# A change to a kernel

A Trainium2 kernel in raw Bass. Each change is traced through the code before it is run; then its result is given, and at the end why.

## The inputs

From the reference program:

~~~python
kernel_name = 'mk_lm_tower_d1_tok_ids1024_r4_0212c5'
~~~

The reference program's inputs, by name, type and shape:

~~~text
x: int32 [64, 128]
L0_tok_level_emb: float32 [32, 256]
L0_attn_Wq: float32 [256, 256]
L0_attn_Wkv: float32 [512, 256]
L0_attn_Wproj: float32 [256, 256]
L0_attn_bproj: float32 [256]
L0_ffn_gate_w: float32 [8, 256]
L0_ffn_gate_b: float32 [8]
L0_ffn_expert_w: float32 [8, 256, 256]
L0_ffn_expert_b: float32 [8, 256]
~~~

## The kernel

This version passes the check below. Parts that the changes do not touch are left out, as marked.

~~~python
from contextlib import ExitStack
import concourse.bass as bass
from concourse import mybir
F32, F32R, BF16 = mybir.dt.float32, mybir.dt.float32r, mybir.dt.bfloat16
I8, I16, I32 = mybir.dt.int8, mybir.dt.int16, mybir.dt.int32
ALU = mybir.AluOpType
ACT = mybir.ActivationFunctionType
AX = mybir.AxisListType
B, N, C = 64, 128, 256
L, H, D = 32, 16, 16
E, K = 8, 2
SCALE_EMB, EPS = 0.15, 1e-5
OPEN, CLOSE = (40, 91, 123), (41, 93, 125)
QF = 16.0
LB = 8
NBLK = L // LB
NT = 4
G = B // NT
KC = C // 128
H4 = H // 4
PARTS = 3
PAIR = NT // 2
PAIRS = G // 2
YT = E // 2
SLOTS = NT * YT
LAG = 8
def layer_kernel(nc, x, emb, wqT, wkT, wvT, wpT, bproj, gwT, gb, ew, eb, out, lev_dram):
    ctx = ExitStack()
    with ctx:
        def sb(name, shape, dt=F32):
            return ctx.enter_context(nc.sbuf_tensor(name, shape, dt))
        def sem(name):
            return ctx.enter_context(nc.semaphore(name))
        part_i = sb("part_i", [128, 1], I32)
        part_bits = sb("part_bits", [128, 6], I32)
        part_f = sb("part_f", [128, 6])
        lev8_i = sb("lev8_i", [128, 1], I32)
        lev8 = sb("lev8", [128, 1])
        lev32 = sb("lev32", [128, 1])
        col = sb("col", [128, 128])
        lower = sb("lower", [128, E, E], BF16)
        ident = sb("ident", [128, 128], BF16)
        identF = sb("identF", [128, 128])
        is_low = sb("is_low", [24, 1])
        quarter = sb("quarter", [128, 4], BF16)
        rep = sb("rep", [128, 4, L], BF16)
        mask_q = sb("mask_q", [128, 8, LB])
        sel = sb("sel", [64, LB, G], F32R)
        sel_h = sb("sel_h", [128, H, L], BF16)
        mask_l = sb("mask_l", [128, LB, B], BF16)
        zeros = sb("zeros", [64, 2 * N])
        warm_up = sb("warm_up", [128, 512], BF16)
        ones = sb("ones", [128, 1], BF16)
        mhalf = sb("mhalf", [128, 1])
        tick = sb("tick", [1, 1])
        tok = sb("tok", [B, N], I32)
# ... lines 57 to 66 left out
        ews = sb("ews", [128, 2, KC, 2 * C])
        ewh = sb("ewh", [128, YT, KC, 2 * C], F32R)
        ewl = sb("ewl", [128, YT, KC, 2 * C], F32R)
# ... lines 70 to 138 left out
                             .rearrange("p (g l j) -> p g l j", g=NT, l=L) for i in range(2))
        bank = [ctx.enter_context(nc.psum_tensor(f"bank{i}", [128, 512], F32)) for i in range(8)]
        ps_xqT = bank[0][:, 0:KC * L // 2].bitcast(BF16).rearrange("p (k l) -> p k l", k=KC)
        ps_qk = bank[1][:, 0:2 * KC * L].rearrange("p (w k l) -> p w k l", w=2, k=KC)
        ps_v = bank[2][:, 0:C]
        ps_levT = bank[3][:, 0:B // 2].bitcast(BF16)
        ps_cnt = bank[4][:, 0:G]
        ps_deep = bank[5][0:1, 0:1]
        ps_cntT = bank[6][:, 0:B]
        ps_s = bank[0][:, 0:H * LB].rearrange("p (h l) -> p h l", h=H)
        ps_sum = bank[1][:, 0:B]
        ps_den = [bank[4 + i][:, :].rearrange("p (g l j) -> p g l j", g=NT, l=LB) for i in range(H4)]
        ps_z = [bank[2], bank[3]]
        ps_h = [bank[0], bank[1]]
        ps_xnT = [bank[4 + t][:, 0:C].rearrange("p (k r) -> p k r", k=KC) for t in range(NT)]
        ps_lg = bank[3][:, 0:NT * 2 * E].rearrange("p (t a e) -> p t a e", t=NT, a=2)
        ps_lgh = bank[2][:, 0:NT * 2 * E].rearrange("p (t a e) -> p t a e", t=NT, a=2)
        ps_gT = bank[3][0:3 * E, :]
        ps_y = [bank[i] for i in (4, 5, 2)]
        ps_o = [bank[6], bank[7]]
        tok_in, emb_in, bp_in = sem("tok_in"), sem("emb_in"), sem("bp_in")
        w_in = {n: sem(f"w{n}_in") for n in "kqvp"}
        gw_in, gb_in, eb_in = sem("gw_in"), sem("gb_in"), sem("eb_in")
        ew_in = [sem(f"ew_in{n}") for n in range(YT)]
        lev_out, levB_in = sem("lev_out"), sem("levB_in")
        rows_in = [sem(f"rows_in{g}") for g in range(NT)]
        stored = sem("stored")
        part_ready, col_ready, pool_s = sem("part_ready"), sem("col_ready"), sem("pool_s")
        table_ready = sem("table_ready")
        rs1_ready, ewl_ready, rs2_ready = sem("rs1_ready"), sem("ewl_ready"), sem("rs2_ready")
        hb_sum, hb_low = sem("hb_sum"), sem("hb_low")
        dve_s = sem("dve_s")
        ident_ready, lev_ready, flag_ready = sem("ident_ready"), sem("lev_ready"), sem("flag_ready")
        levT_ready, onehot_ready = sem("levT_ready"), sem("onehot_ready")
        cnt_ready, cntT_ready = sem("cnt_ready"), sem("cntT_ready")
        row_high, row_mid, row_low = sem("row_high"), sem("row_mid"), sem("row_low")
        rest_ready = sem("rest_ready")
        h0_ready, ve1_ready, xq_ready = sem("h0_ready"), sem("ve1_ready"), sem("xq_ready")
        xqT_ready, kT_ready, v_ready = sem("xqT_ready"), sem("kT_ready"), sem("v_ready")
# ... lines 178 to 186 left out
        dve_staged = sem("dve_staged")
        w8_ready, wb_ready, cnt16_ready = sem("w8_ready"), sem("wb_ready"), sem("cnt16_ready")
        e_ready, own_ready, ewh_ready = sem("e_ready"), sem("own_ready"), sem("ewh_ready")
        hb_high, gwh_ready = sem("hb_high"), sem("gwh_ready")
        z8_ready, xh_ready, exg_ready = sem("z8_ready"), sem("xh_ready"), sem("exg_ready")
        gateT_ready, act_staged, h1_ready = sem("gateT_ready"), sem("act_staged"), sem("h1_ready")
        q8k8_ready, v8_ready = sem("q8k8_ready"), sem("v8_ready")
        centred = sem("centred")
        xqT_ps, qk_ps, v_ps, levT_ps, cnt_ps, deep_ps = (sem(n) for n in (
            "xqT_ps", "qk_ps", "v_ps", "levT_ps", "cnt_ps", "deep_ps"))
        cntT_ps, sum_ps = sem("cntT_ps"), sem("sum_ps")
        s_ps, den_ps, z_ps, h1_ps, xnT_ps = (sem(n) for n in ("s_ps", "den_ps", "z_ps", "h1_ps", "xnT_ps"))
        lgh_ps, lg_ps, gT_ps, bias_ps, y_ps, o_ps = (sem(n) for n in (
            "lgh_ps", "lg_ps", "gT_ps", "bias_ps", "y_ps", "o_ps"))
        W_ORDER = "kqvp"
        w_dram = {"k": wkT, "q": wqT, "v": wvT, "p": wpT}
        OUT_CHUNK = 4
        def by_act(n):
            g, q = divmod(n, PAIRS)
            return YT * g + q // 2 + LAG < SLOTS or q % 2 == 0
        def act_pairs(n):
            return sum(by_act(m) for m in range(n))
        DVE_FIRST = NT * PAIRS - act_pairs(NT * PAIRS)
        STORES_PER_PASS = B // OUT_CHUNK
        def order(t):
            return (0, 2, 4, 1, 3, 5, 6, 7) if t == 0 else range(E)
        def sum_of(t, e):
            i = order(t).index(e)
            return 0 if i == 1 and t == 0 else i % 2
        def reads_to(s):
            t, n = divmod(s, YT)
            return E * t + 1 + max(order(t).index(e) for e in (2 * n, 2 * n + 1))
        def y_bank(s):
            return (ps_y + ps_o)[s] if s < 5 else ps_y[(s - 5) % 3]
        block = ctx.enter_context(nc.Block())
        @block.sync
        def _(sp):
# ... lines 224 to 232 left out
            for n in range(2):
                sp.dma_start(ews[:, n, :, :], ew[:, n]).then_inc(ew_in[n], 16)
            sp.wait_ge(lev_ready, 1)
            sp.dma_start(lev_dram, lev[:, :]).then_inc(lev_out, 16)
# ... lines 237 to 241 left out
            for n in range(2, YT):
                sp.wait_ge(ewl_ready, KC * (n - 1))
                sp.dma_start(ews[:, n % 2, :, :], ew[:, n]).then_inc(ew_in[n], 16)
            def relayout(blk, g):
                for part, ready in enumerate((row_high, row_mid, row_low)):
                    sp.wait_ge(ready, NT * blk + g + 1)
                    at = 32 * g + LB * part
                    sp.dma_start(rows[at:at + LB, :, :], row3[g % 2][:, part, :]).then_inc(rows_in[g], 16)
            def first_store():
                for i in range(2):
                    sp.wait_ge(act_staged, i + 1)
                    sp.dma_start(out[2 * i:2 * i + 2].rearrange("b n c -> n b c"), stage[:, 2 * i:2 * i + 2, :])\
                        .then_inc(stored, 16)
            def store(g, chunks, staged=True):
                for c in chunks:
                    b0 = G * g + OUT_CHUNK * c
                    if staged:
                        n = PAIRS * g + OUT_CHUNK // 2 * (c + 1)
                        sp.wait_ge(act_staged, act_pairs(n))
                        if n > act_pairs(n):
                            sp.wait_ge(dve_staged, n - act_pairs(n))
                    sp.dma_start(out[b0:b0 + OUT_CHUNK].rearrange("b n c -> n b c"),
                                 stage[:, b0:b0 + OUT_CHUNK, :]).then_inc(stored, 16)
            CHUNKS = G // OUT_CHUNK
# ... lines 266 to 277 left out
            with sp.If(more > 0):
# ... lines 279 to 282 left out
                for g in range(NT):
                    store(g, range(CHUNKS), staged=False)
                sp.wait_ge(stored, 16 * (2 * STORES_PER_PASS + 1))
            sp.wait_ge(stored, 16 * (STORES_PER_PASS + 1))
        @block.gpsimd
        def _(pool):
            p = nc.gpsimd
            p.iota(part_i[:, :], pattern=[[0, 1]], base=0, channel_multiplier=1).then_inc(part_ready, 1)
            p.iota(col[:, :], pattern=[[1, 128]], base=0, channel_multiplier=0,
                   allow_small_or_imprecise_dtypes=True).then_inc(col_ready, 1)
            p.memset(mhalf[:, :], -0.5).then_inc(pool_s, 1)
            p.iota(lev_table[:, :, :, :], pattern=[[0, NT], [1, L], [0, G]], base=0, channel_multiplier=0,
                   allow_small_or_imprecise_dtypes=True).then_inc(table_ready, 1)
            pool.wait_ge(pool_s, 1)
            pool.wait_ge(ve1_ready, 1)
            p.tensor_tensor(rs1[:, :], ve1[:, :], mhalf[0:L, :], ALU.pow).then_inc(rs1_ready, 1)
            pool.wait_ge(rs1_ready, 1)
            pool.wait_ge(bp_in, 16)
            p.tensor_tensor(hb[:, :], h0[:, :], bp2[:, :], ALU.add).then_inc(hb_sum, 1)
            pool.wait_ge(hb_high, 1)
            p.tensor_tensor(hbp[32:64, :], hb[32:64, :], hbp[32:64, :].bitcast(F32), ALU.subtract).then_inc(hb_low, 1)
            pool.wait_ge(hb_low, 1)
            def low_weights(n):
                pool.wait_ge(ewh_ready, n + 1)
                for k in range(KC):
                    p.tensor_tensor(ewl[:, n, k, :], ews[:, n % 2, k, :], ewh[:, n, k, :].bitcast(F32), ALU.subtract)\
                        .then_inc(ewl_ready, 1)
            for n in range(YT - 1):
                low_weights(n)
            def one_block(blk):
                for i in range(PAIR):
                    pool.wait_ge(ve2_ready, PAIR * blk + i + 1)
                    p.tensor_tensor(rs2[:, 2 * i:2 * i + 2], ve2[:, 2 * i:2 * i + 2], mhalf[:, :].broadcast_to([128, 2]),
                                    ALU.pow).then_inc(rs2_ready, 1)
                if isinstance(blk, int):
                    low_weights(YT - 1)
            one_block(0)
            pool.wait_ge(deep_ready, 1)
            more = pool.value_load(deep[0:1, 0:1], min_val=0, max_val=B)
            with pool.If(more > 0):
                with pool.Fori(1, NBLK) as blk:
                    one_block(blk)
                pool.wait_ge(rs2_ready, PAIR * NBLK)
            pool.wait_ge(rs2_ready, PAIR)
        @block.scalar
        def _(act):
            a = nc.scalar
            act.dma_start(emb2[:, :], emb.rearrange("(a l) c -> a l c", a=1).broadcast_to([2, L, C]))\
                .then_inc(emb_in, 16)
            def quantise(n):
                w = W_ORDER[n]
                act.wait_ge(w_in[w], 16)
                a.activation(w_8[w][:, :, :], w_f[w][:, :, :], ACT.Copy, scale=QF).then_inc(w8_ready, 1)
                act.wait_ge(w8_ready, n + 1)
                a.activation(w_b[w][:, :, :], w_8[w][:, :, :], ACT.Copy, scale=1 / QF).then_inc(wb_ready, 1)
            def high_weights(n):
                act.wait_ge(ew_in[n], 16)
                a.activation(ewh[:, n, :, :], ews[:, n % 2, :, :], ACT.Copy).then_inc(ewh_ready, 1)
            quantise(0)
            quantise(1)
            quantise(2)
            act.wait_ge(hb_sum, 1)
            a.activation(hbp[:, :], hb[:, :], ACT.Copy).then_inc(hb_high, 1)
            act.wait_ge(qk_ps, 1)
            a.activation(q8[:, :, :], ps_qk[:, 0], ACT.Copy, scale=QF).then_inc(q8k8_ready, 1)
            a.activation(k8[:, :, :], ps_qk[:, 1], ACT.Copy, scale=QF).then_inc(q8k8_ready, 1)
            act.wait_ge(q8k8_ready, 2)
            a.activation(kT4[:, :, :, :], k8[:, :, :].rearrange("p k (a l) -> p k a l", a=1)
                         .broadcast_to([128, KC, 4, L]), ACT.Copy, scale=1 / QF).then_inc(kT_ready, 1)
            act.wait_ge(v_ps, 1)
            a.activation(v8[:, :], ps_v, ACT.Copy, scale=QF).then_inc(v8_ready, 1)
            def one_block(blk):
                first = isinstance(blk, int)
                act.wait_ge(s8_ready, blk + 1)
                a.activation(ex[:, :, :], s8[0:L, :, :], ACT.Exp, scale=1 / QF).then_inc(e_ready, 1)
                a.activation(exh[:, :, :], s8[0:L, :, :], ACT.Exp, scale=1 / QF).then_inc(e_ready, 1)
                if first:
                    act.wait_ge(cntT_ps, 1)
                    a.activation(cnt16[:, :], ps_cntT[0:L, :], ACT.Copy, scale=1 / QF).then_inc(cnt16_ready, 1)
                for i in range(4):
                    own = s8[32 * i:32 * i + 32, :, :].rearrange("p (a b) l -> p a b l", a=H4)[:, :, i, :]
                    a.activation(ex_own[32 * i:32 * i + 32, :, :], own, ACT.Exp, scale=1 / QF).then_inc(own_ready, 1)
                if first:
                    high_weights(0)
                    quantise(3)
                if first:
                    act.wait_ge(gw_in, 16)
                    a.activation(gw2[:, :, 0, :], gw[:, :, :], ACT.Copy).then_inc(gwh_ready, 1)
                    high_weights(1)
                    high_weights(2)
                for k, cols in ((0, slice(0, 512)), (1, slice(0, 256)), (1, slice(256, 512))):
                    act.wait_ge(z_ps, KC * blk + k + 1)
                    a.activation(z8[:, k, cols], ps_z[k][:, cols], ACT.Copy, scale=1 / QF).then_inc(z8_ready, 1)
                if first:
                    high_weights(YT - 1)
                for t in range(NT):
                    act.wait_ge(nmean_ready, PAIR * blk + t // 2 + 1)
                    a.activation(xc[t], ps_h[t // 2][:, C * (t % 2):C * (t % 2) + C], ACT.Identity,
                                 bias=nmean[:, t:t + 1]).then_inc(centred, 1)
                for t in range(NT):
                    act.wait_ge(xnT_ps, NT * blk + t + 1)
                    a.activation(xh[:, t, :, :], ps_xnT[t], ACT.Copy).then_inc(xh_ready, 1)
                act.wait_ge(top_ready, blk + 1)
                a.activation(exg[:, :, :], lgm[:, :, :], ACT.Exp).then_inc(exg_ready, 1)
                act.wait_ge(gT_ps, blk + 1)
                for i in range(PAIR):
                    a.activation(gateT[:, 256 * i:256 * i + 256], ps_gT[:, 256 * i:256 * i + 256], ACT.Copy)\
                        .then_inc(gateT_ready, 1)
                for t in range(NT):
                    act.wait_ge(bias_ps, PAIR * blk + t // 2 + 1)
                    a.activation(h1[t], ps_h[t // 2][:, C * (t % 2):C * (t % 2) + C], ACT.Copy).then_inc(h1_ready, 1)
                def move(g, pairs):
                    if not first:
                        return
                    for q in pairs:
                        if by_act(PAIRS * g + q):
                            act.wait_ge(o_ps, PAIRS * g + q + 1)
                            b0 = G * g + 2 * q
                            a.activation(stage[:, b0:b0 + 2, :].rearrange("p b c -> p (b c)"), ps_o[q % 2][:, :],
                                         ACT.Copy).then_inc(act_staged, 1)
                for s in range(SLOTS + LAG):
                    g, n = divmod(s - LAG, YT)
                    if s >= LAG:
                        move(g, range(2 * n, 2 * n + 2))
            one_block(0)
            act.wait_ge(deep_ready, 1)
            more = act.value_load(deep[0:1, 0:1], min_val=0, max_val=B)
            with act.If(more > 0):
                with act.Fori(1, NBLK) as blk:
                    one_block(blk)
                act.wait_ge(gateT_ready, PAIR * NBLK)
            act.wait_ge(gateT_ready, PAIR)
        @block.vector
        def _(dve):
            v = nc.vector
            done = [0, 0]
            def mark(ins, blk=None):
                done[blk is not None] += 1
                ins.then_inc(dve_s, 1)
                return done[1] if blk is not None else done[0]
            def need(n, blk=None):
                dve.wait_ge(dve_s, n if blk is None else done[0] + STEPS * blk + n)
            def flat(c, n):
                return col[:, 0:c].rearrange("p (c a) -> p c a", a=1).broadcast_to([128, c, n])
            v.memset(zeros[:, :], 0.0)
            v.memset(warm_up[:, :], 0.0)
            v.memset(ones[:, :], 1.0)
            v.memset(scan_in[:, :, 1], float(L - 1))
            dve.wait_ge(part_ready, 1)
            for n, (value, op) in enumerate(((127, ALU.bitwise_and), (31, ALU.bitwise_and), (63, ALU.bitwise_and),
                                             (4, ALU.logical_shift_right), (5, ALU.logical_shift_right),
                                             (3, ALU.logical_shift_right))):
                v.tensor_scalar(part_bits[:, n:n + 1], part_i[:, :], value, None, op)
            need(mark(v.tensor_scalar(lev8_i[:, :], part_i[:, :], LB - 1, None, ALU.bitwise_and)))
            v.tensor_copy(lev8[:, :], lev8_i[:, :])
            v.tensor_copy(lev32[:, :], part_bits[:, 1:2])
            need(mark(v.tensor_copy(part_f[:, :], part_bits[:, :])))
            dve.wait_ge(col_ready, 1)
            v.tensor_scalar(identF[:, :], col[:, :], part_f[:, 0:1], None, ALU.is_equal)
            v.tensor_scalar(quarter[:, :], col[:, 0:4], part_f[:, 4:5], None, ALU.is_equal)
            v.tensor_scalar(rep[:, :, :], col[:, 0:L].rearrange("p (a l) -> p a l", a=1).broadcast_to([128, 4, L]),
                            part_f[:, 1:2], None, ALU.is_equal)
            v.tensor_scalar(is_low[:, :], part_f[0:3 * E, 5:6], 1.0, None, ALU.is_equal)
            v.tensor_scalar(ident[:, :], col[:, :], part_f[:, 0:1], None, ALU.is_equal).then_inc(ident_ready, 1)
            v.tensor_scalar(mask_q[:, :, :], flat(8, LB), part_f[:, 3:4], None, ALU.is_equal)
            v.tensor_scalar(mask_l[:, :, :], flat(LB, B), lev8[:, :], None, ALU.is_equal)
            v.tensor_scalar(sel_h[:, :, :], flat(H, L), part_f[:, 5:6], None, ALU.is_equal)
            dve.wait_ge(emb_in, 16)
            v.tensor_scalar(h0[:, :], emb2[:, :], SCALE_EMB, None, ALU.mult).then_inc(h0_ready, 1)
            dve.wait_ge(tok_in, 16)
            d1 = mark(v.tensor_scalar(delta[:, :], tok[:, :], float(OPEN[0]), float(1 - L), ALU.is_equal, ALU.add))
            dve.wait_ge(h0_ready, 1)
            s1 = mark(v.bn_stats(st1[:, :], h0[0:L, :]))
            need(d1)
            d2 = mark(v.scalar_tensor_tensor(delta[:, :], tok[:, :], float(OPEN[1]), delta[:, :], ALU.is_equal, ALU.add))
            need(s1)
            s2 = mark(v.bn_aggr(mv1[:, :], st1[:, :]))
            need(d2)
            d3 = mark(v.scalar_tensor_tensor(delta[:, :], tok[:, :], float(OPEN[2]), delta[:, :], ALU.is_equal, ALU.add))
            need(s2)
            v.tensor_scalar(ve1[:, :], mv1[:, 1:2], EPS, QF ** -2, ALU.add, ALU.mult).then_inc(ve1_ready, 1)
            need(d3)
            need(mark(v.scalar_tensor_tensor(delta[:, :], tok[:, :], float(CLOSE[0]), delta[:, :], ALU.is_equal, ALU.subtract)))
# ... lines 466 to 470 left out
            need(x1)
            v.tensor_scalar(xq[:, :], xq8[:, :], 1 / QF, None, ALU.mult).then_inc(xq_ready, 1)
            need(d6)
            d7 = mark(v.tensor_tensor_scan(scan_out[:, :, :].rearrange("p n t -> p (n t)"),
# ... lines 475 to 482 left out
            dve.wait_ge(levT_ps, 1)
            v.tensor_copy(levT[:, :], ps_levT).then_inc(levT_ready, 1)
            need(m1)
            v.tensor_scalar(deep_flag[:, :], lev_max[:, :], float(LB), None, ALU.is_ge).then_inc(flag_ready, 1)
            dve.wait_ge(levT_ready, 1)
            dve.wait_ge(table_ready, 1)
            v.tensor_tensor(onehot[:, :, :, :], levT[:, :].rearrange("p (g a j) -> p g a j", g=NT, a=1)
                            .broadcast_to([128, NT, L, G]), lev_table[:, :, :, :], ALU.is_equal).then_inc(onehot_ready, 1)
            def one_block(blk):
                done[1] = 0
                first = isinstance(blk, int)
                def step(ins):
                    return mark(ins, blk)
                def after(n):
                    need(n, blk)
                def values(i):
                    v.scalar_tensor_tensor(v_blk[:, i], flat(4, D), part_f[:, 4:5],
                                           v8[:, 64 * i:64 * i + 64].rearrange("p (b d) -> p b d", b=4),
                                           ALU.is_equal, ALU.mult).then_inc(v_ready, 1)
                if first:
                    dve.wait_ge(q8k8_ready, 1)
                for k in range(KC):
                    v.scalar_tensor_tensor(
                        q_blk[:, k], q8[:, k:k + 1, bass.ds(blk * LB, LB)].broadcast_to([128, 8, LB]),
                        1 / QF, mask_q[:, :, :], ALU.mult, ALU.mult).then_inc(q_blk_ready, 1)
                if first:
                    dve.wait_ge(deep_ps, 1)
                    v.tensor_copy(deep[:, :], ps_deep).then_inc(deep_ready, 1)
                dve.wait_ge(s_ps, blk + 1)
                v.tensor_scalar(s8[:, :, :], ps_s, D ** -0.5 * QF, None, ALU.mult).then_inc(s8_ready, 1)
                if first:
                    dve.wait_ge(cnt_ps, 1)
                    v.tensor_tensor(cnt[:, :, :], ps_cnt.rearrange("p (a j) -> p a j", a=1).broadcast_to([128, NT, G]),
                                    quarter[:, :].rearrange("p (g a) -> p g a", a=1).broadcast_to([128, NT, G]),
                                    ALU.mult).then_inc(cnt_ready, 1)
                    dve.wait_ge(v8_ready, 1)
                    values(0)
                    values(1)
                dve.wait_ge(e_ready, 2 * blk + 2)
                v.tensor_tensor(exl[:, :, :], ex[:, :, :], exh[:, :, :].bitcast(F32), ALU.subtract).then_inc(exl_ready, 1)
                if first:
                    dve.wait_ge(cntT_ps, 1)
# ... lines 525 to 530 left out
                for part in range(PARTS):
# ... lines 532 to 535 left out
                    v.tensor_tensor(rden_x[:, part], rden3[:, part:part + 1, :].broadcast_to([128, LB, B]),
                                    mask_l[:, :, :], ALU.mult).then_inc(rden_ready, 1)
                    if part < PARTS - 1:
                        after(n)
                if not first:
                    v.tensor_scalar(lev8[:, :], lev8[:, :], float(LB), None, ALU.add).then_inc(lev8_ready, 1)
                    v.tensor_scalar(lev32[:, :], lev32[:, :], float(-LB), None, ALU.add).then_inc(lev8_ready, 1)
                    dve.wait_ge(lev8_ready, 2 * blk + 0)
                v.tensor_scalar(sel[:, :, :], flat(LB, G)[0:64], lev32[0:64, :], None, ALU.is_equal).then_inc(sel_ready, 1)
                c = cntT[:, :].rearrange("p (g a j) -> p g a j", g=NT, a=1).broadcast_to([128, NT, LB, G])
                dve.wait_ge(own_ready, 4 * blk + 4)
                def probabilities(i):
                    dve.wait_ge(den_ps, H4 * blk + i + 1)
                    if i >= 2:
                        dve.wait_ge(pc_ready, H4 * blk + i - 1)
                    own = ex_own[:, i, :].rearrange("p (g l j) -> p g l j", g=1, j=1).broadcast_to([128, NT, LB, G])
                    v.tensor_tensor(p16[i % 2][:, :, :, :], ps_den[i], own, ALU.mult).then_inc(p16_ready, 1)
                probabilities(0)
                for i in range(H4):
                    if i + 1 < H4:
                        probabilities(i + 1)
                    dve.wait_ge(p16_ready, H4 * blk + i + 1)
                    v.tensor_tensor(pc[:, i], p16[i % 2][:, :, :, :], c, ALU.mult).then_inc(pc_ready, 1)
                def picks(quarters):
                    for i in quarters:
                        at = slice(i * G * N // 4, (i + 1) * G * N // 4)
                        v.tensor_scalar(pick[:, :, :].rearrange("p j n -> p (j n)")[:, at], levB[:, at], lev8[:, :], None,
                                        ALU.is_equal).then_inc(pick_ready, 1)
                if first:
                    v.tensor_tensor(lower[:, :, :], col[:, 0:E].rearrange("p (a f) -> p a f", a=1)
# ... lines 566 to 570 left out
                for i in range(PAIR):
                    dve.wait_ge(z8_ready, 3 * blk + i + 2)
                    v.tensor_scalar(zq[:, :, 256 * i:256 * i + 256], z8[:, :, 256 * i:256 * i + 256], 1 / QF, None,
                                    ALU.mult).then_inc(zq_ready, 1)
                if first:
                    dve.wait_ge(gwh_ready, 1)
                    v.tensor_tensor(gw2[:, :, 1, :], gw[:, :, :], gw2[:, :, 0, :].bitcast(F32), ALU.subtract).then_inc(gwl_ready, 1)
                def norm_stats(i):
                    dve.wait_ge(h1_ps, PAIR * blk + i + 1)
                    for t in (2 * i, 2 * i + 1):
                        n = step(v.bn_stats(st2[:, t], ps_h[i][:, C * (t % 2):C * (t % 2) + C]))
# ... lines 582 to 591 left out
                def norm(t):
                    if t % 2 == 0:
                        dve.wait_ge(rs2_ready, PAIR * blk + t // 2 + 1)
                    dve.wait_ge(centred, NT * blk + t + 1)
                    v.tensor_scalar(xn2[t], xc[t], rs2[:, t:t + 1], None, ALU.mult).then_inc(xn2_ready, 1)
                norm_stats(0)
                norm_stats(1)
# ... lines 599 to 609 left out
                if first:
                    after(b2)
                    v.scalar_tensor_tensor(eb3[:, :], ebs[:, :], is_low[:, :], eb3[:, :].bitcast(F32),
                                           ALU.mult, ALU.add).then_inc(eb3_ready, 1)
                if first:
                    dve.wait_ge(gb_in, 16)
                dve.wait_ge(lgh_ps, blk + 1)
                after(step(v.tensor_tensor(lg[:, :, :], ps_lgh[:, :, 1], gbB[:, :].rearrange("p (a e) -> p a e", a=1)
                                           .broadcast_to([128, NT, E]), ALU.add)))
                after(step(v.tensor_tensor(lg[:, :, :], ps_lgh[:, :, 0], lg[:, :, :], ALU.add)))
                dve.wait_ge(lg_ps, blk + 1)
                after(step(v.tensor_tensor(lg[:, :, :], ps_lg[:, :, 0], lg[:, :, :], ALU.add)))
                f = lg[:, :, :].rearrange("p t (a f) -> p t a f", a=1).broadcast_to([128, NT, E, E])
# ... lines 623 to 646 left out
                def combine(t, e):
                    n, odd = divmod(e, 2)
                    s = YT * t + n
                    if odd == 0:
                        dve.wait_ge(y_ps, SLOTS * blk + s + 1)
                    base = E * (NT * blk + t)
                    at, y, g = acc[t % 2][:, sum_of(t, e), :], y_bank(s)[:, odd * C:(odd + 1) * C], gate[:, t, e:e + 1]
# ... lines 654 to 665 left out
                def result(t):
# ... lines 667 to 673 left out
                    dve.wait_ge(row_high, NT * blk + t + 1)
                    v.tensor_tensor(rest[:, :], res[:, :], out3[:, 0, :], ALU.subtract).then_inc(rest_ready, 1)
                    dve.wait_ge(rest_ready, NT * blk + t + 1)
                    v.tensor_copy(out3[:, 1, :], rest[:, :]).then_inc(row_mid, 1)
                    dve.wait_ge(row_mid, NT * blk + t + 1)
                    v.tensor_tensor(out3[:, 2, :], rest[:, :], out3[:, 1, :], ALU.subtract).then_inc(row_low, 1)
                def move(g, pairs):
                    for q in pairs:
                        if first and by_act(PAIRS * g + q):
                            continue
                        dve.wait_ge(o_ps, PAIRS * (NT * blk + g) + q + 1)
                        b0 = G * g + 2 * q
                        at = stage[:, b0:b0 + 2, :].rearrange("p b c -> p (b c)")
                        if first:
                            v.tensor_copy(at, ps_o[q % 2][:, :]).then_inc(dve_staged, 1)
                        else:
                            v.tensor_tensor(at, at, ps_o[q % 2][:, :], ALU.add).then_inc(dve_staged, 1)
                for s in range(SLOTS + LAG):
# ... lines 692 to 699 left out
                    if s >= LAG:
                        g, n = divmod(s - LAG, YT)
                        move(g, range(2 * n, 2 * n + 2))
                assert done[1] == STEPS + (2 if first else 0), done
                if first:
                    done[0] += 2
            STEPS = 26
# ... lines 707 to 709 left out
            with dve.If(more > 0):
                dve.wait_ge(stored, 16 * (STORES_PER_PASS + 1))
                with dve.Fori(1, NBLK) as blk:
                    one_block(blk)
                dve.wait_ge(res_ready, NT * NBLK)
            dve.wait_ge(res_ready, NT)
        @block.tensor
        def _(pe):
            mm = nc.tensor.matmul
            def warm(n, b=bank[7]):
                for _ in range(n):
                    mm(b[:, :], ident[:, :], warm_up[:, :], start=True, stop=True)
            pe.wait_ge(ident_ready, 1)
            pe.wait_ge(xq_ready, 1)
            for k in range(KC):
                ins = nc.tensor.transpose(ps_xqT[:, k, :], xq[:, k * 128:(k + 1) * 128], ident[0:L, 0:L])
            ins.then_inc(xqT_ps, 1)
            pe.wait_ge(xqT_ready, 1)
            pe.wait_ge(wb_ready, 2)
            for i, w in enumerate("qk"):
                for m in range(KC):
                    for k in range(KC):
                        ins = mm(ps_qk[:, i, m, :], w_b[w][:, k, m * 128:(m + 1) * 128], xqT4[:, k, 0, :],
                                 start=(k == 0), stop=(k == KC - 1))
            ins.then_inc(qk_ps, 1)
            pe.wait_ge(wb_ready, 3)
            for k in range(KC):
                ins = mm(ps_v, xqT4[:, k, :, :].rearrange("p a l -> p (a l)"), w_b["v"][:, k, :],
                         start=(k == 0), stop=(k == KC - 1))
            ins.then_inc(v_ps, 1)
            pe.wait_ge(lev_ready, 1)
            nc.tensor.transpose(ps_levT, lev[:, :], ident[0:64, 0:64]).then_inc(levT_ps, 1)
            pe.wait_ge(flag_ready, 1)
            mm(ps_deep, deep_flag[:, :], ones[0:64, :], start=True, stop=True).then_inc(deep_ps, 1)
            def one_block(blk):
                first = isinstance(blk, int)
# ... lines 746 to 755 left out
                for k in range(KC):
                    pe.wait_ge(q_blk_ready, KC * blk + k + 1)
                    ins = mm(ps_s[:, 8 * k:8 * k + 8, :], kT4[:, k, :, :].rearrange("p a l -> p (a l)"), q_blk[:, k],
                             start=True, stop=True)
                ins.then_inc(s_ps, 1)
                if first:
                    warm(1)
                    pe.wait_ge(cnt_ready, 1)
                    mm(ps_cntT, rep[:, :, :].rearrange("p a l -> p (a l)"), cnt[:, :, :].rearrange("p g j -> p (g j)"),
                       start=True, stop=True).then_inc(cntT_ps, 1)
                pe.wait_ge(exl_ready, blk + 1)
                if first:
                    pe.wait_ge(cnt16_ready, 1)
                mm(ps_sum, exh[:, :, :].rearrange("p h l -> p (h l)"), cnt16[:, :], start=True, stop=False)
                mm(ps_sum, exl[:, :, :].rearrange("p h l -> p (h l)"), cnt16[:, :], start=False, stop=True)\
                    .then_inc(sum_ps, 1)
                if first:
                    warm(4)
                if first:
                    pe.wait_ge(cntT_ready, 1)
                    pe.wait_ge(deep_ready, 1)
                for i in range(H4):
                    for part in range(PARTS):
                        if i == 0:
                            pe.wait_ge(rden_ready, PARTS * blk + part + 1)
                        ins = mm(ps_den[i], sel_h[:, 4 * i:4 * i + 4, :].rearrange("p a l -> p (a l)"),
                                 rden_x[:, part].rearrange("p l (g j) -> p g l j", g=NT),
                                 start=(part == 0), stop=(part == PARTS - 1))
                    ins.then_inc(den_ps, 1)
                for i in range(H4):
                    pe.wait_ge(pc_ready, H4 * blk + i + 1)
                    if first:
                        pe.wait_ge(v_ready, i + 1)
                    at = 64 * (i % 2)
                    ins = mm(ps_z[i // 2][at:at + 64, :], v_blk[:, i].rearrange("p a d -> p (a d)"),
                             pc[:, i].rearrange("p g l j -> p (g l j)"), start=True, stop=True)
                    if i % 2:
                        ins.then_inc(z_ps, 1)
                w = sel[:, :, :].rearrange("p l j -> p (l j)")
                for i in range(PAIR):
                    pe.wait_ge(zq_ready, PAIR * blk + i + 1)
                    if i == 0:
                        pe.wait_ge(sel_ready, blk + 1)
                    if i == 0 and first:
                        pe.wait_ge(wb_ready, 4)
                        pe.wait_ge(hb_low, 1)
                    for t in (2 * i, 2 * i + 1):
                        o = ps_h[i][:, C * (t % 2):C * (t % 2) + C]
                        for k in range(KC):
                            mm(o, zq[:, k, t * 128:(t + 1) * 128], w_b["p"][:, k, :], start=(t % 2 == 0 and k == 0),
                               stop=False, skip_group_check=True)
                        ins = mm(o, w, hbp[:, :], start=False, stop=True, skip_group_check=True)
                    ins.then_inc(h1_ps, 1)
                def transposed(t):
                    pe.wait_ge(xn2_ready, NT * blk + t + 1)
                    for k in range(KC):
                        ins = nc.tensor.transpose(ps_xnT[t][:, k, :], xn2[t][:, k * 128:(k + 1) * 128], identF[:, :])
                    ins.then_inc(xnT_ps, 1)
                def products(o, t, k, high, low, start, stop):
                    mm(o, xh[:, t, k, :], high, start=start, stop=False)
                    mm(o, xh[:, t, k, :], low, start=False, stop=False)
                    return mm(o, xl[:, t, k, :], high, start=False, stop=stop)
                def logits(x, ready, cols):
                    ps = ps_lgh if x is xh else ps_lg
                    for t in range(NT):
                        pe.wait_ge(ready, NT * blk + t + 1)
                        if first and t == 0 and x is xh:
                            pe.wait_ge(gwl_ready, 1)
                        for k in range(KC):
                            ins = mm(ps[:, t].rearrange("p a e -> p (a e)")[:, 0:cols], x[:, t, k, :],
                                     gw2[:, k].rearrange("p a e -> p (a e)")[:, 0:cols], start=(t == 0 and k == 0),
                                     stop=(k == KC - 1), skip_group_check=True)
                    return ins
                def expert_pair(s, k):
                    t, n = divmod(s, YT)
                    if k == 0 and s >= 5:
                        pe.wait_ge(y_read, E * NT * blk + reads_to(s - 5 if s < 8 else s - 3))
                    if k == 0 and s == 2:
                        pe.wait_ge(top_ready, blk + 1)
                    if first and t == 0:
                        pe.wait_ge(ewl_ready, KC * n + k + 1)
                    ins = products(y_bank(s)[:, :], t, k, ewh[:, n, k, :], ewl[:, n, k, :], k == 0, k == KC - 1)
                    if k == KC - 1:
                        ins.then_inc(y_ps, 1)
                GATED = 2
                def expand(g, pairs):
                    for q in pairs:
# ... lines 843 to 852 left out
                            elif by_act(n - 2):
                                pe.wait_ge(act_staged, act_pairs(n - 1))
                            else:
                                pe.wait_ge(dve_staged, n - 1 - act_pairs(n - 1))
                        at = 32 * g
                        for half in range(2):
                            j = 2 * q + half
                            ins = mm(ps_o[q % 2][:, half * C:(half + 1) * C],
                                     pick[at:at + PARTS * LB, j, :], rows[at:at + PARTS * LB, j, :],
                                     start=True, stop=True)
                        ins.then_inc(o_ps, 1)
                if first:
                    warm(5)
                for t in range(NT):
                    transposed(t)
                logits(xh, xh_ready, 2 * E).then_inc(lgh_ps, 1)
                logits(xl, xl_ready, E).then_inc(lg_ps, 1)
                for s in range(SLOTS + LAG):
                    if s < SLOTS:
                        expert_pair(s, 0)
                        if s == GATED:
                            pe.wait_ge(gate_ready, blk + 1)
                            for t in range(NT):
                                ins = nc.tensor.transpose(ps_gT[:, 128 * t:128 * t + 128],
                                                          gate3[:, t].rearrange("p a e -> p (a e)").bitcast(F32),
                                                          identF[:, :])
                            ins.then_inc(gT_ps, 1)
                        expert_pair(s, 1)
                        if s == GATED:
                            if first:
                                pe.wait_ge(eb3_ready, 1)
                            for t in range(NT):
                                pe.wait_ge(gateT_ready, PAIR * blk + t // 2 + 1)
                                ins = mm(ps_h[t // 2][:, C * (t % 2):C * (t % 2) + C], gateT[:, 128 * t:128 * t + 128],
                                         eb3[:, :], start=False, stop=True, skip_group_check=True)
                                if t % 2:
                                    ins.then_inc(bias_ps, 1)
                    if s >= LAG:
                        g, n = divmod(s - LAG, YT)
# ... lines 892 to 899 left out
_INS = ["x", "emb", "wqT", "wkT", "wvT", "wpT", "bproj", "gwT", "gb", "ew", "eb"]
def kernel(**inputs):
# ... lines 902 to 904 left out
    def by_channel(w):
        return np.asarray(w).T.reshape(KC, 128, -1).transpose(1, 0, 2)
# ... lines 907 to 923 left out
    args = [nc.dram_tensor(n, a.shape, mybir.dt.from_np(a.dtype), kind="ExternalInput").ap() for n, a in arrays.items()]
    out = nc.dram_tensor("out", (B, N, C), F32, kind="ExternalOutput").ap()
    lev_dram = nc.dram_tensor("lev_dram", (B, N), BF16, kind="Internal").ap()
# ... lines 927 to 930 left out
~~~

## The check

Each version is built for the chip and then run in the instruction-level simulator with its race detector on. The run must end, and the outputs must be finite and agree with the reference within bounds. A version can fail by a data race, a semaphore race, a deadlock, NaN or inf, wrong values, a read of memory that it has not written, or a refusal by the build. The simulator fills memory that was never written with NaN and refuses most reads of bytes that still belong to an earlier tile. The race detector takes semaphore waits and drains, with what follows from them, as order. Queue order serves between TensorE's matmuls and transposes, except in the row-tile case below; on another engine it does not order a compute instruction's write after an earlier compute instruction's read, whatever the distance. It also counts as data races, when nothing orders them, two engines on one PSUM bank and 32-partition quadrant, reads included; two matmuls from different row tiles of one tiling mode into one bank and quadrant; and two Pool instructions in which different Q7 cores both read or both write the same 16 partitions, the cores being counted from each operand's start partition. A wait on an engine's compute instruction covers its earlier compute instructions. Most reads of SBUF or PSUM bytes last written under another tensor's name are refused, padding included.

## Change 1, to the kernel above

~~~diff
--- before.py
+++ after.py
@@ -41,6 +41,7 @@
         lower = sb("lower", [128, E, E], BF16)
         ident = sb("ident", [128, 128], BF16)
         identF = sb("identF", [128, 128])
+        minus = sb("minus", [128, 128], F32R)
         is_low = sb("is_low", [24, 1])
         quarter = sb("quarter", [128, 4], BF16)
         rep = sb("rep", [128, 4, L], BF16)
@@ -148,7 +149,7 @@
         ps_s = bank[0][:, 0:H * LB].rearrange("p (h l) -> p h l", h=H)
         ps_sum = bank[1][:, 0:B]
         ps_den = [bank[4 + i][:, :].rearrange("p (g l j) -> p g l j", g=NT, l=LB) for i in range(H4)]
-        ps_z = [bank[2], bank[3]]
+        ps_z = ps_low = [bank[2], bank[3]]
         ps_h = [bank[0], bank[1]]
         ps_xnT = [bank[4 + t][:, 0:C].rearrange("p (k r) -> p k r", k=KC) for t in range(NT)]
         ps_lg = bank[3][:, 0:NT * 2 * E].rearrange("p (t a e) -> p t a e", t=NT, a=2)
@@ -196,8 +197,8 @@
             "xqT_ps", "qk_ps", "v_ps", "levT_ps", "cnt_ps", "deep_ps"))
         cntT_ps, sum_ps = sem("cntT_ps"), sem("sum_ps")
         s_ps, den_ps, z_ps, h1_ps, xnT_ps = (sem(n) for n in ("s_ps", "den_ps", "z_ps", "h1_ps", "xnT_ps"))
-        lgh_ps, lg_ps, gT_ps, bias_ps, y_ps, o_ps = (sem(n) for n in (
-            "lgh_ps", "lg_ps", "gT_ps", "bias_ps", "y_ps", "o_ps"))
+        lgh_ps, lg_ps, gT_ps, bias_ps, y_ps, o_ps, low_ps = (sem(n) for n in (
+            "lgh_ps", "lg_ps", "gT_ps", "bias_ps", "y_ps", "o_ps", "low_ps"))
         W_ORDER = "kqvp"
         w_dram = {"k": wkT, "q": wqT, "v": wvT, "p": wpT}
         OUT_CHUNK = 4
@@ -302,20 +303,11 @@
             pool.wait_ge(hb_high, 1)
             p.tensor_tensor(hbp[32:64, :], hb[32:64, :], hbp[32:64, :].bitcast(F32), ALU.subtract).then_inc(hb_low, 1)
             pool.wait_ge(hb_low, 1)
-            def low_weights(n):
-                pool.wait_ge(ewh_ready, n + 1)
-                for k in range(KC):
-                    p.tensor_tensor(ewl[:, n, k, :], ews[:, n % 2, k, :], ewh[:, n, k, :].bitcast(F32), ALU.subtract)\
-                        .then_inc(ewl_ready, 1)
-            for n in range(YT - 1):
-                low_weights(n)
             def one_block(blk):
                 for i in range(PAIR):
                     pool.wait_ge(ve2_ready, PAIR * blk + i + 1)
                     p.tensor_tensor(rs2[:, 2 * i:2 * i + 2], ve2[:, 2 * i:2 * i + 2], mhalf[:, :].broadcast_to([128, 2]),
                                     ALU.pow).then_inc(rs2_ready, 1)
-                if isinstance(blk, int):
-                    low_weights(YT - 1)
             one_block(0)
             pool.wait_ge(deep_ready, 1)
             more = pool.value_load(deep[0:1, 0:1], min_val=0, max_val=B)
@@ -338,6 +330,10 @@
             def high_weights(n):
                 act.wait_ge(ew_in[n], 16)
                 a.activation(ewh[:, n, :, :], ews[:, n % 2, :, :], ACT.Copy).then_inc(ewh_ready, 1)
+            def low_weights(n):
+                for k in range(KC):
+                    act.wait_ge(low_ps, KC * n + k + 1)
+                    a.activation(ewl[:, n, k, :], ps_low[k][:, :], ACT.Copy).then_inc(ewl_ready, 1)
             quantise(0)
             quantise(1)
             quantise(2)
@@ -364,11 +360,12 @@
                     a.activation(ex_own[32 * i:32 * i + 32, :, :], own, ACT.Exp, scale=1 / QF).then_inc(own_ready, 1)
                 if first:
                     high_weights(0)
+                    high_weights(1)
                     quantise(3)
-                if first:
+                    low_weights(0)
                     act.wait_ge(gw_in, 16)
                     a.activation(gw2[:, :, 0, :], gw[:, :, :], ACT.Copy).then_inc(gwh_ready, 1)
-                    high_weights(1)
+                    low_weights(1)
                     high_weights(2)
                 for k, cols in ((0, slice(0, 512)), (1, slice(0, 256)), (1, slice(256, 512))):
                     act.wait_ge(z_ps, KC * blk + k + 1)
@@ -376,9 +373,13 @@
                 if first:
                     high_weights(YT - 1)
                 for t in range(NT):
+                    if first and t == PAIR:
+                        low_weights(2)
                     act.wait_ge(nmean_ready, PAIR * blk + t // 2 + 1)
                     a.activation(xc[t], ps_h[t // 2][:, C * (t % 2):C * (t % 2) + C], ACT.Identity,
                                  bias=nmean[:, t:t + 1]).then_inc(centred, 1)
+                if first:
+                    low_weights(3)
                 for t in range(NT):
                     act.wait_ge(xnT_ps, NT * blk + t + 1)
                     a.activation(xh[:, t, :, :], ps_xnT[t], ACT.Copy).then_inc(xh_ready, 1)
@@ -439,6 +440,7 @@
             need(mark(v.tensor_copy(part_f[:, :], part_bits[:, :])))
             dve.wait_ge(col_ready, 1)
             v.tensor_scalar(identF[:, :], col[:, :], part_f[:, 0:1], None, ALU.is_equal)
+            v.tensor_scalar(minus[:, :], col[:, :], part_f[:, 0:1], -1.0, ALU.is_equal, ALU.mult)
             v.tensor_scalar(quarter[:, :], col[:, 0:4], part_f[:, 4:5], None, ALU.is_equal)
             v.tensor_scalar(rep[:, :, :], col[:, 0:L].rearrange("p (a l) -> p a l", a=1).broadcast_to([128, 4, L]),
                             part_f[:, 1:2], None, ALU.is_equal)
@@ -719,6 +721,13 @@
             def warm(n, b=bank[7]):
                 for _ in range(n):
                     mm(b[:, :], ident[:, :], warm_up[:, :], start=True, stop=True)
+            def low_weights(n):
+                pe.wait_ge(ewh_ready, n + 1)
+                for k in range(KC):
+                    if KC * n + k >= 2:
+                        pe.wait_ge(ewl_ready, KC * n + k - 1)
+                    mm(ps_low[k][:, :], identF[:, :], ews[:, n % 2, k, :], start=True, stop=False)
+                    mm(ps_low[k][:, :], minus[:, :], ewh[:, n, k, :], start=False, stop=True).then_inc(low_ps, 1)
             pe.wait_ge(ident_ready, 1)
             pe.wait_ge(xq_ready, 1)
             for k in range(KC):
@@ -770,7 +779,10 @@
                 mm(ps_sum, exl[:, :, :].rearrange("p h l -> p (h l)"), cnt16[:, :], start=False, stop=True)\
                     .then_inc(sum_ps, 1)
                 if first:
-                    warm(4)
+                    pe.wait_ge(v8_ready, 1)
+                    pe.wait_ge(levT_ready, 1)
+                    low_weights(0)
+                    low_weights(1)
                 if first:
                     pe.wait_ge(cntT_ready, 1)
                     pe.wait_ge(deep_ready, 1)
@@ -786,6 +798,7 @@
                     pe.wait_ge(pc_ready, H4 * blk + i + 1)
                     if first:
                         pe.wait_ge(v_ready, i + 1)
+                        pe.wait_ge(ewl_ready, 2 * KC)
                     at = 64 * (i % 2)
                     ins = mm(ps_z[i // 2][at:at + 64, :], v_blk[:, i].rearrange("p a d -> p (a d)"),
                              pc[:, i].rearrange("p g l j -> p (g l j)"), start=True, stop=True)
@@ -862,9 +875,12 @@
                                      start=True, stop=True)
                         ins.then_inc(o_ps, 1)
                 if first:
-                    warm(5)
+                    low_weights(2)
+                    low_weights(3)
                 for t in range(NT):
                     transposed(t)
+                if first:
+                    pe.wait_ge(ewl_ready, YT * KC)
                 logits(xh, xh_ready, 2 * E).then_inc(lgh_ps, 1)
                 logits(xl, xl_ready, E).then_inc(lg_ps, 1)
                 for s in range(SLOTS + LAG):
~~~

### Trace

1. The hunks in order.
   - New SBUF tensor `minus`, [128,128] F32R, 512 bytes per partition.
   - `ps_low` becomes a second name for `ps_z`, banks 2 and 3.
   - New semaphore `low_ps`.
   - Pool loses `low_weights`: its subtracts into `ewl`, its `ewh_ready` waits and its `ewl_ready` increments.
   - ACT gains `low_weights(n)`: wait `low_ps`, copy `ps_low[k]` to `ewl`, increment `ewl_ready`.
   - ACT's first block is reordered: high 0, high 1, quantise 3, low 0, gw, low 1, high 2, z8, high 3, centring t=0,1, low 2, centring t=2,3, low 3.
   - DVE writes `minus` after `identF`.
   - PE gains `low_weights(n)`, two matmuls per k into `ps_low[k]`.
   - PE loses `warm(4)`; it gains waits on `v8_ready` and `levT_ready`, then low 0 and low 1.
   - PE waits `ewl_ready` 4 before the z matmuls.
   - PE loses `warm(5)`, gains low 2 and low 3, and waits `ewl_ready` 8 before `logits`.

2. `minus`: who writes it before PE reads it? DVE writes it before `v.tensor_scalar(ident...)...then_inc(ident_ready, 1)`. PE starts with `pe.wait_ge(ident_ready, 1)`, and a wait on an engine's compute instruction covers its earlier compute instructions. The same wait covers `identF`. Its inputs `col` and `part_f` are waited for two lines above, by `col_ready` and `need(mark(...))`. The instruction carries no `mark`, so `done` and the `dve_s` counts do not move. The value is (col == partition) * -1, with zeros elsewhere; a negative zero adds nothing.

3. Operands of the PE pair. `mm(ps_low[k][:, :], identF[:, :], ews[:, n % 2, k, :], start=True, stop=False)` has F32 on both sides, K=128, M=128, N=512. The output is 512 fp32, exactly one bank, which the Trainium skill's PSUM page gives as the limit. The second matmul has F32R on both sides; `minus` and `ewh` are both written as F32R by their producers. Does changing dtype inside a group matter? PSUM accumulates in fp32 whatever the input, and the kernel's `ps_h` group likewise holds both `w_b["p"]` products and the F32R `hbp` product. The first matmul starts the group and covers the whole bank; the second adds at the same elements. Nothing else is issued between them, so no other start can clear the bits.

4. Values. The identity gives ews[p, c] for each output partition, and the second matmul adds -ewh[p, c]. The sum is ews - ewh, a small remainder that fp32 holds, as the Pool subtract produced. ACT copies it into `ewl` as F32R, the dtype stored before. Index check: `ews[:, n % 2, k, :]` pairs with `ewh[:, n, k, :]` and the copy goes to `ewl[:, n, k, :]`. The n and k agree on both engines.

5. Counts, first trips.
   - PE low 0 waits `ewh_ready` 1. k=0 gives index 0, k=1 gives index 1, so neither waits on `ewl_ready`; they post `low_ps` 1 and 2.
   - PE low 1 waits `ewh_ready` 2. Index 2 waits `ewl_ready` 1 and index 3 waits `ewl_ready` 2; they post 3 and 4.
   - ACT low 0 waits `low_ps` 1, 2 and posts `ewl_ready` 1, 2. Low 1 waits 3, 4 and posts 3, 4.
   - Could PE wait on ewh 2 while ACT waits on PE? ACT issues `high_weights(1)` before `low_weights(0)`, so both ewh counts arrive before ACT first waits on `low_ps`.

6. The middle of the schedule. ACT goes to `high_weights(2)`, waiting `ew_in[2]`. SP issues that load after `sp.wait_ge(ewl_ready, KC * (n - 1))`, which is 2 for n=2, already posted. PE meanwhile goes to the `ps_den` matmuls, which need `rden_ready` from DVE. DVE's `own_ready` wait is met by ACT work before `high_weights(0)`. PE's z matmuls wait `ewl_ready` 4, posted by ACT before `high_weights(2)`. DVE's `gwh_ready` wait comes after `zq`; ACT posts it between low 0 and low 1. No cycle appears.

7. The end of the schedule.
   - After z8, ACT runs `high_weights(3)`; its load needs `ewl_ready` 4, posted.
   - PE low 2 waits ewh 3, then `ewl_ready` 3 and 4, all posted, and gives `low_ps` 5 and 6.
   - ACT centres t=0,1 on `nmean_ready` 1, then runs low 2, posting 5 and 6.
   - PE low 3 waits ewh 4 and `ewl_ready` 5, 6, and gives 7 and 8.
   - ACT centres t=2,3, then low 3 posts 7 and 8.
   - PE then does `transposed(t)`, needing `xn2_ready`. DVE `norm` needs `rs2_ready` and `centred`, neither of which depends on `transposed`.
   - Then PE passes `ewl_ready` 8. ACT's `xnT_ps` waits follow low 3. `norm_stats` is partly left out; its printed wait is `h1_ps`, posted before PE's low 2.

8. Banks 2 and 3 before low 0. Earlier users are `ps_v`, read by ACT, and `ps_levT`, read by DVE. PE waits `v8_ready` 1 and `levT_ready` 1, each posted by the reading instruction itself. Both readers are finished, so there is neither an overwrite nor a bank collision.

9. Alternation. PE writes bank 2 for n=1 only after `ewl_ready` 1, the ACT read of bank 2 for n=0. At that moment ACT may read bank 3, a different bank. Index 3 waits `ewl_ready` 2, the bank 3 read. For n=3, waits 5 and 6 are the reads of indices 4 and 5. The Trainium skill's PSUM rule about two engines on one bank and quadrant is kept on each trip.

10. Low to z, and z to low 2. z writes both banks after `ewl_ready` 4, so all four ACT copies are done. For low 2, have ACT's three z8 reads ended? PE has passed `zq_ready` 2; DVE's i=1 there waited `z8_ready` 3, so yes. After low 3, `ps_lgh` takes bank 2 and `ps_lg`, `ps_gT` bank 3, behind `pe.wait_ge(ewl_ready, YT * KC)`. The bank 2 use by `y_bank` comes later still.

11. SBUF reuse of `ews`. The slot 0 reload for n=2 must follow ACT's high 0 and PE's low 0. `ewl_ready` 2 is posted by ACT, later on its queue than high 0, and after `low_ps` 2, which covers both PE reads of `ews`. n=3 with count 4 is the same for slot 1. PE reads `ews` for n behind `ewh_ready` n+1, itself behind `ew_in[n]`. The `ewh_ready` wait covers the RAW on `ewh` as well.

12. Removed waits. Pool waited for `ewh_ready`; PE now holds that wait itself. Pool's remaining `ve2_ready` to `rs2_ready` chain does not use `ewl`. Expert reads of `ewl` keep `pe.wait_ge(ewl_ready, KC * n + k + 1)`. `warm` results in bank 7 have no reader, and `ps_den` restarts the bank. Each of `ewl_ready` and `low_ps` has one incrementing engine in order, so no wait can be met by different increments.

13. A new gate: `ewl_ready` 2 now follows `quantise(3)`, hence `w_in["p"]`. If SP issued that load after the n loop there would be a cycle. The printed SP lines after the loop issue row transfers and stores; the weight loads lie in left-out lines, and nothing printed places this one late.

14. Loop passes: every added call sits under `first`, so later blocks keep their old counts.

15. Forecast: no fault was found. The riskiest access is PE's overwrite of banks 2 and 3 by low 2 after z, closed by `pe.wait_ge(zq_ready, PAIR * blk + i + 1)` resting on `z8_ready` 3. The remaining doubt is the builder's view of the F32 matmul and the unseen load order. The version should pass.

Verdict before the run: it passes the check (chance of passing: 86 in 100).

### Result

The version passed the check.

## Why change 1 passed

A near version failed with a data race:

~~~text
PsumBankConflict: PSUM bank conflict (core 0): PE WRITE(bank2) and the earlier Activation READ(bank2) both use PSUM bank 2, partitions 0-31, and nothing orders them: the earlier instruction is Activation instruction #27 and engine PE is only synchronized with Activation instructions through #25.
Prior Instruction I-314 : ACT Activation wait:S[low_ps]>=3 out=[dt.float32r@ewl_set+1024:[[4096, 128], [1, 512]]] in=[dt.float32@bank2_set:[[512, 128], [1, 512]], 0, 1, 0] func=ActivationFunctionType.Copy  update:S[ewl_ready]++1
[cut]
~~~

From that version to this one:

~~~diff
--- before.py
+++ after.py
@@ -799,4 +799,5 @@
                     if first:
                         pe.wait_ge(v_ready, i + 1)
+                        pe.wait_ge(ewl_ready, 2 * KC)
                     at = 64 * (i % 2)
                     ins = mm(ps_z[i // 2][at:at + 64, :], v_blk[:, i].rearrange("p a d -> p (a d)"),
@@ -879,4 +880,6 @@
                 for t in range(NT):
                     transposed(t)
+                if first:
+                    pe.wait_ge(ewl_ready, YT * KC)
                 logits(xh, xh_ready, 2 * E).then_inc(lgh_ps, 1)
                 logits(xl, xl_ready, E).then_inc(lg_ps, 1)
~~~

The easiest break was bank reuse. `ps_low` is `ps_z`, so banks 2 and 3 pass from PE's remainder products, read by ACT into `ewl`, to PE's z matmuls. Before z, PE's own `low_weights(1)` waits only reach `ewl_ready` 2 (`KC * n + k - 1` at n=1, k=1), which leaves ACT's third and fourth copies unordered with z.

`pe.wait_ge(ewl_ready, 2 * KC)`, that is 4, covers them. The near version lacked it. Its message names a PE write to bank 2 against an ACT read that waited `low_ps` 3 and writes `ewl` at offset 1024, which is n=1, k=0: the third copy. PE's writing instruction is cut from the message; it is likely the first z matmul, `ps_z[0]`.

The second line, `pe.wait_ge(ewl_ready, YT * KC)`, repeats for copies 7 and 8 an order that exists already: before it writes `ps_lgh`, `logits` waits on `xh_ready`, which ACT posts after `low_weights(3)`. No run shows it missing by itself.

The deciding rule is in the message, and the Trainium skill's PSUM page agrees: two engines on one bank and quadrant must be ordered, reads included.

On a chip. No chip run of this version is shown, and a pass in the simulator leaves that open.

The trace in hindsight. The forecast was right. Step 10 decided it: "z writes both banks after `ewl_ready` 4", the line the near version lacked. Its wait before the logits is there as quoted, though the `xh_ready` wait in `logits` would already order the last copies. Step 9 counts PE's own waits correctly.

Step 7's counts recompute: indices 4 and 5 wait 3 and 4. 

Step 13 rested on left-out SP lines, and step 7 partly on `norm_stats`. The pass settles for the simulator that the `w_in["p"]` load order makes no cycle and that the builder accepts the F32 and F32R pair.

To carry over. When PSUM banks get an added use between existing ones, check that the next PE write waits for the last reader's count, not just for the counts the added loop itself waits on.
